# A change to a kernel

A Trainium2 kernel in raw Bass. Each change is traced through the code before it is run; then its result is given, and at the end why.

## The kernel

This version passes the check below. Parts that the changes do not touch are left out, as marked.

~~~python
from contextlib import ExitStack
import concourse.bass as bass
from concourse import mybir
ALU = mybir.AluOpType
ACT = mybir.ActivationFunctionType
F32 = mybir.dt.float32
I32 = mybir.dt.int32
BF16 = mybir.dt.bfloat16
F16 = mybir.dt.float16
AX_X = mybir.AxisListType.X
ds = bass.ds
P = 128
D = 64
T = 8
GE = P * T
W = 40
RING = 3
TWO = 2
NP = 125
BLK = 5
CN = NP * BLK
BC = BLK * D
# ... lines 23 to 25 left out
ROUND = 12582912.0
# ... lines 27 to 32 left out
def steps(eng, count, unroll, body):
    assert count % unroll == 0
    for slot in range(unroll):
        body(slot, slot)
    with eng.Fori(1, count // unroll) as turn:
        for slot in range(unroll):
            body(turn * unroll + slot, slot)
def piped(eng, count, unroll, stages, between=None, alone=None):
    assert count % unroll == 0
    longest = max(lag for lag, _ in stages)
    alone = alone or -(-max(longest, 1) // unroll) * unroll
    def step(c, s):
        for lag, body in stages:
            if not isinstance(c, int) or 0 <= c - lag < count:
                body(c - lag, (s - lag) % unroll)
    for c in range(alone):
        step(c, c % unroll)
    if between:
        between()
    with eng.Fori(alone // unroll, count // unroll) as turn:
        for s in range(unroll):
# ... lines 54 to 59 stand in the diff
    assert alone % unroll == 0 and alone >= longest
    def step(c, s):
        for lag, body in stages:
            if not isinstance(c, int) or 0 <= c - lag < count:
                body(c - lag, (s - lag) % unroll)
    for c in range(alone):
        step(c, c % unroll)
    with eng.Fori(alone // unroll, whole) as turn:
        for s in range(unroll):
            step(turn * unroll + s, s)
    for c in range(whole * unroll, count + longest):
        step(c, c % unroll)
def wait_step(eng, sem, g, each=1):
    if not isinstance(g, int) or g >= 0:
        eng.wait_ge(sem, (g + 1) * each)
def wait_count(eng, sem, n):
    if n > 0:
        eng.wait_ge(sem, n)
def build(nc, x, src, dst, edge_attr, edge_weight, w1, b1, w2, b2, u1, c1, u2, c2, out):
    N = x.shape[0]
    E = src.shape[0]
    NB = N // NP
    CHUNKS = NB // BLK
    FULL = E // GE
    GROUPS = FULL + 1
    OVERLAP = FULL * GE - (E - GE)
    HALF = (GROUPS // 2 + 1, GROUPS // 2 - 1)
# ... lines 87 to 91 left out
    KEYS = NB * WT
    PARAMETERS = 9
    WINDOWS = -(-N // W)
    assert GROUPS % 2 == 0 and HALF[0] % 2 == 0 and max(HALF) <= P and KEYS <= 512
    assert N == NB * NP and NB == CHUNKS * BLK and CHUNKS % 2 == 0 and FULL % RING == 0
    per_group = N * GE / E
    SUMMED = [min(GROUPS, -int(-(CN * (c + 1) + SLACK) // per_group) + 1) for c in range(CHUNKS)]
# ... lines 99 to 111 left out
    adjacency = [nc.dram_tensor(f"adjacency{h}", (HALF[h], P, ROW), F32, kind="Internal").ap() for h in range(2)]
    partial = nc.dram_tensor("partial", (BATCHES, P, COLS), F32, kind="Internal").ap()
    with ExitStack() as ctx:
# ... lines 115 to 118 left out
        def sem(name):
            return ctx.enter_context(nc.semaphore(name))
        x_all = sb("x_all", [NP, NB * D])
# ... lines 122 to 129 left out
        sq = sb("sq", [NP, 2, BC])
        nodes = sb("nodes", [P, 2 * N + W])
        hT = nodes[0:D + 1, 0:N]
        acc1 = nodes[0:D + 1, N:]
        acc2 = nodes[0:D, 0:N + W]
        t_stage = sb("t_stage", [D + 1, 2, CN])
        stage = sb("stage", [P, STAGE * ROW])
        tiles = stage[:, :].rearrange("p (s h c) -> p s h c", s=STAGE, h=NB)
        early = stage[:, 0:10 * GE].rearrange("g (k h e) -> g k h e", k=5, h=2)
        wgt_g = early[:, 0]
        dst_i = early[:, 1].bitcast(I32)
        rel_g = early[:, 1]
        src_i = early[:, 2].bitcast(I32)
        hi_g = early[:, 2]
        src_f = early[:, 3]
# ... lines 145 to 152 left out
        base = sb("base", [P, 2])
# ... lines 154 to 170 left out
        lo_g = rings[:, 0:2 * GE].rearrange("g (h e) -> g h e", h=2)
# ... lines 172 to 182 left out
        def quad(at, n):
            return bld_bf[:, 2 * at:2 * at + 4 * n].rearrange("p (e t) -> p e t", t=4)
        hot_eq = [quad(s * QW, P) for s in range(2)]
        hot_w = [[quad(2 * QW + s * (PARTS * QW + KW) + k * QW, P) for k in range(PARTS)] for s in range(2)]
        hot_key = [bld_bf[:, 2 * at:2 * at + 4 * KEYS].rearrange("p (t c) -> p t c", t=4)
                   for at in (2 * QW + PARTS * QW, 2 * QW + 2 * PARTS * QW + KW)]
# ... lines 189 to 201 left out
        w1a = sb("w1a", [D + 1, D])
# ... lines 203 to 210 left out
        pair = [psum(f"pair{i}", [P, 2, 512]) for i in range(4)]
        ea_bank = pair[0][:, 0, :]
        q_bank = pair[0][:, 1, :]
        sum_bank = pair[1][:, 0, :]
        mid_bank = pair[1][:, 1, :]
        build_bank = [pair[2][:, 0, :], pair[2][:, 1, :], pair[3][:, 0, :]]
        u_bank = [pair[3][:, 1, 0:COLS], pair[3][:, 0, 0:COLS]]
        turn_bank = pair[2][:, 0, 0:D]
        add_bank = pair[2][0:D, 1, 0:2 * W]
        def wide(slot):
            return pair[slot][0:D, :, :].rearrange("f b n -> f (b n)")[:, 0:BLK * P].rearrange(
# ... lines 222 to 229 stand in the diff
        wgt_loaded = sem("wgt_loaded")
        par_loaded = sem("par_loaded")
        consts_set = sem("consts_set")
        iotas_set = sem("iotas_set")
        twice_made = sem("twice_made")
        pool_step = sem("pool_step")
        pe_held = sem("pe_held")
        ones_set = sem("ones_set")
        src_made = sem("src_made")
        hi_made = sem("hi_made")
        lo_made = sem("lo_made")
# ... lines 241 to 279 left out
        t1_made = sem("t1_made")
# ... lines 281 to 327 left out
        def blocks(dram, c):
            return dram[ds(c * CN, CN), :].rearrange("(b p) f -> p b f", p=NP)
        def chunked(t, c):
            return t[:, ds(c * BC, BC)]
        def by_block(ap):
            return ap.rearrange("p (b f) -> p b f", f=D)
# ... lines 334 to 337 left out
        def edge_row(place):
            return E - GE if isinstance(place, int) and place == 0 else (place - 1) * GE
        def first_of(h):
            return h * HALF[0]
        def gathered_wait(eng, g, slot, before):
            turns = -(-(before - slot) // RING) if before else 0
            if isinstance(g, int):
                eng.wait_ge(gathered[slot], (g // RING + 1 + turns) * 16 * T)
            else:
                eng.wait_ge(gathered[slot], ((g - slot) // RING + 1 + turns) * 16 * T)
        def kept_group(g):
# ... lines 349 to 371 stand in the diff
                sp.dma_start(ea_ring[:, slot, :].rearrange("p (t f) -> p t f", f=D),
                             rows_of).then_inc(ea_loaded[slot], 16)
# ... lines 374 to 380 stand in the diff
                skip = ready_for(g // 2) * BLK * GC
                sp.wait_ge(tile_kept, (g + 1) * T)
                dram, at = kept_group(g)
                sp.dma_start(dram[at, :, skip:ROW], stage[:, g % STAGE * ROW + skip:(g % STAGE + 1) * ROW]
                             ).then_inc(adj_stored[g % STAGE], 16)
            def store_partial(b):
                n = direct_upto(b)
                sp.wait_ge(direct_kept, n)
                sp.dma_start(partial[b, :, :], s_stage[:, n % 2, :]).then_inc(s_stored[n % 2], 16)
            def load_partial(b):
                n = direct_upto(b) - 1
                if n >= SLOTS:
                    sp.wait_ge(piece_used, FIRST_PIECE[b - SLOTS + 1])
                sp.dma_start(s_back[:, n % SLOTS, :], partial[b, :, :]).then_inc(s_loaded[n % SLOTS], 16)
            def load_piece(b, n, low, high):
                slot = n % PIECES
                if n >= PIECES:
                    sp.wait_ge(piece_used, n - PIECES + 1)
                width = (high - low) * BLK * GC
                dram, at = kept_group(2 * b)
                sp.dma_start(piece[:, slot, 0:2 * width].rearrange("p (g w) -> p g w", g=2),
                             dram[at:at + 2, :, low * BLK * GC:high * BLK * GC].rearrange("g p w -> p g w")).then_inc(piece_loaded[slot], 16)
            def store_out(c, slot):
                wait_step(sp, out_staged, c)
                sp.dma_start(blocks(out, c), by_block(chunked(x_all, c))).then_inc(out_stored[slot], 16)
# ... lines 406 to 417 left out
            def fast_end():
                sp.wait_ge(direct_kept, direct_upto(BATCHES - 1))
                for s in range(STAGE):
                    sp.wait_ge(adj_stored[s], 16 * len(range(s, GROUPS, STAGE)))
                for s in range(2):
                    n = direct_upto(BATCHES - 1)
                    sp.wait_ge(s_stored[s], 16 * sum(i % 2 == s for i in range(1, n + 1)))
# ... lines 425 to 435 left out
            def store_t2(c, slot):
                wait_step(sp, h2_staged, c)
                sp.dma_start(blocks(table2, c), by_block(chunked(row_all, c))).then_inc(t2_stored[slot], 16)
            sp.wait_ge(fast_made, 2)
            fast = sp.value_load(fast_i[0:1, 0:1], min_val=0, max_val=1)
            with sp.If(fast > 0):
                fast_groups()
                fast_end()
            with sp.Else():
                steps(sp, GROUPS, TWO, load_ea)
                steps(sp, CHUNKS, 2, store_t2)
                for s in range(2):
                    sp.wait_ge(t2_stored[s], 16 * CHUNKS // 2)
                steps(sp, CHUNKS, 2, store_out)
            for s in range(2):
                sp.wait_ge(t1_stored[s], 16 * CHUNKS // 2)
                sp.wait_ge(out_stored[s], 16 * CHUNKS // 2)
        @block.gpsimd
        def _(pool):
            pool.memset(eps[:, :], 1e-5).then_inc(consts_set, 1)
            pool.memset(ones[:, :], 1.0).then_inc(consts_set, 1)
# ... lines 457 to 459 left out
            pool.affine_select(out=ident[:, :], in_=ident[:, :], compare_op=ALU.not_equal, fill=1.0, base=0,
                               pattern=[[-1, P]], channel_multiplier=1).then_inc(consts_set, 1)
            pool.iota(iota[:, :], [[1, 2 * W]], base=0, channel_multiplier=0,
                      allow_small_or_imprecise_dtypes=True).then_inc(consts_set, 1)
            pool.memset(bad[:, :], 0.0).then_inc(consts_set, 1)
            pool.memset(t_stage[:, :, :], 1.0).then_inc(consts_set, 1)
            pool.dma_start(w1a[0:D, :], w1[0:D, :]).then_inc(w1_loaded, 16)
            pool.dma_start(w1a[D:D + 1, :], b1.rearrange("(o f) -> o f", o=1)).then_inc(w1_loaded, 16)
            for to, of in ((w1b2[0:D, 0:D], w1[D:2 * D, :]),
                           (w1b2[D:P, D:P], w1[D:2 * D, :]), (w2b[0:D, :], w2),
                           (w2b[D:D + 1, :], b2.rearrange("(o f) -> o f", o=1)),
                           (u1a[0:D, :], u1[0:D, :]), (u1b[:, :], u1[D:2 * D, :]), (u2_s[0:D, :], u2),
                           (u1a[D:D + 1, :], c1.rearrange("(o f) -> o f", o=1)),
                           (u2_s[D:D + 1, :], c2.rearrange("(o f) -> o f", o=1))):
                pool.dma_start(to, of).then_inc(par_loaded, 16)
            for t in (t_base, t_max, t_min):
                pool.memset(t[:, :, :], 0.0).then_inc(consts_set, 1)
            pool.memset(base[:, :], 0.0).then_inc(consts_set, 1)
            pool.iota(least[:, :], [[HALF[0], 2]], base=-1, channel_multiplier=1,
                      allow_small_or_imprecise_dtypes=True).then_inc(consts_set, 1)
# ... lines 480 to 516 stand in the diff
                        out=rows[:, slot, t, :], out_offset=None, in_=table,
                        in_offset=bass.IndirectOffsetOnAxis(ap=idx[:, g, t:t + 1], axis=0),
                    ).then_inc(gathered[slot], 16)
            def gather1(g):
                if g >= RING:
                    pool.wait_ge(pre_made, g - RING + 1)
                gather(table1, g, g % RING)
            def gather2(g):
                if g >= RING:
                    pool.wait_ge(group_done, GROUPS + g - RING + 1)
# ... lines 527 to 533 stand in the diff
            for g in range(GROUPS):
                gather1(g)
            pool.wait_ge(pre_made, GROUPS)
            pool.wait_ge(fast_made, 2)
            fast = pool.value_load(fast_i[0:1, 0:1], min_val=0, max_val=1)
            with pool.If(fast > 0):
                pool.nop()
            with pool.Else():
                for s in range(2):
                    pool.wait_ge(t2_stored[s], 16 * CHUNKS // 2)
                for g in range(GROUPS):
                    gather2(g)
        @block.scalar
        def _(act):
            def square(n):
                def body(c, slot):
                    wait_step(act, ln_cent, c + (n - 1) * CHUNKS)
                    act.activation(sq[:, slot, :], chunked(cent, c), ACT.Square).then_inc(ln_sq, 1)
                return body
            def root(n):
                def body(c, slot):
                    wait_step(act, ln_var, c + (n - 1) * CHUNKS)
# ... lines 556 to 567 stand in the diff
                wait_step(act, t1_made, c)
                act.copy(chunked(row_all, c), tall(slot)).then_inc(t1_staged, 1)
            def keep(j, to):
                h, q = j // 2 % 2, j % 2
                g0, n = first_of(h), HALF[h]
                act.wait_ge(table_turned, j + 1)
                act.copy(to[:, g0:g0 + n, 4 * q:4 * q + 4].rearrange("p g t -> p t g"),
                         pair[3][:, j % 2, :].rearrange("p (t g) -> p t g", g=P)[:, :, 0:n]).then_inc(kept_act, 1)
# ... lines 576 to 582 stand in the diff
                keep(j, wgt)
            act.wait_ge(base_turned, 2)
            for h in range(2):
                last = act.copy(base_row[:, first_of(h):first_of(h) + HALF[h]],
                                pair[3][0:1, 1, h * P:h * P + HALF[h]])
            last.then_inc(base_made, 1)
            for h in range(2):
                b0, n = first_of(h) // 2, HALF[h] // 2
                act.wait_ge(cols_turned, h + 1)
                turned = pair[2][:, h, 0:HALF[h]].rearrange("c (b o) -> c b o", o=2)
                for o in range(2):
                    last = act.copy(node_off[o * D:(o + 1) * D, b0:b0 + n], turned[o * D:(o + 1) * D, :, o])
            last.then_inc(cols_kept, 1)
            def keep_eaT(g, slot, bank):
                wait_step(act, ea_turned, g)
                wait_step(act, q_made, g - TWO)
                act.copy(eaT[:, slot, :, :].rearrange("p a e -> p (a e)"), bank).then_inc(eaT_kept, 1)
# ... lines 600 to 603 left out
            def keep_tile(g, t):
# ... lines 605 to 609 left out
                act.copy(tiles[:, g % STAGE, :, t * WT:(t + 1) * WT],
                         build_bank[i % 3][:, 0:KEYS].rearrange("p (h w) -> p h w", w=WT)).then_inc(tile_kept, 1)
            def keep_partial(b):
# ... lines 613 to 616 left out
                act.copy(s_stage[:, n % 2, :], u_bank[0]).then_inc(direct_kept, 1)
            def relu_g(c, half):
                cols = (0, SPLIT * NP) if half == 0 else (SPLIT * NP, CN)
                act.wait_ge(g_made, 2 * c + half + 1)
                wait_count(act, up_made, c)
                act.activation(t_stage[0:D, 0, cols[0]:cols[1]], mid_bank[0:D, 0:cols[1] - cols[0]],
                               ACT.Relu).then_inc(g_staged, 1)
            def clear_sums(c):
                last = N + W if c == CHUNKS - 1 else (c + 1) * CN
                act.wait_ge(g_made, 2 * c + 2)
                act.activation(acc2[:, c * CN:last], ones[0:D, 0:1].to_broadcast([D, last - c * CN]), ACT.Copy,
                               scale=0.0).then_inc(acc2_cleared, 1)
            def fast_groups():
# ... lines 630 to 632 left out
                for s in range(GROUPS + 6):
# ... lines 634 to 645 left out
                    for c in range(CHUNKS):
# ... lines 647 to 652 left out
                        if s == SUMMED[c] + 3:
                            square(2)(c, 0)
                        if s == SUMMED[c] + 4:
                            root(2)(c, 0)
            def keep_u(b):
# ... lines 658 to 661 left out
                act.copy(u_side[:, b % 2, :].rearrange("p (g c) -> p g c", g=2)[:, :, 0:GC],
                         u_bank[b % 2].rearrange("p (g c) -> p g c", g=2)).then_inc(u_kept, 1)
            def keep_turned(b):
                act.wait_ge(u_turned, b + 1)
                wait_count(act, f_made, b - 1)
                act.copy(u_turn[:, b % 2, :], turn_bank).then_inc(u_turn_kept, 1)
# ... lines 668 to 673 left out
            def stage_g(c, slot):
                wait_step(act, g_made, c)
                wait_step(act, up_made, c - 2)
                act.activation(t_stage[0:D, slot, :].rearrange("f (b n) -> f b n", n=NP),
                               wide(slot)[:, :, 0:NP], ACT.Relu).then_inc(g_staged, 1)
            def stage_a(c, slot):
                wait_step(act, a_turned, c - 2)
                act.copy(t_stage[0:D, slot, :], acc2[:, ds(c * CN, CN)]).then_inc(a_staged, 1)
# ... lines 682 to 688 left out
            with act.Else():
# ... lines 690 to 692 left out
                piped(act, CHUNKS, 2, ((0, stage_g), (2, root(2)), (1, square(2))))
# ... lines 694 to 697 left out
                steps(act, CHUNKS, 2, stage_a)
        @block.tensor
        def _(pe):
            def hold():
                pe.sem_inc(pe_held, 1)
            pe.wait_ge(consts_set, 6)
            def turn_half(j):
                h, q = j // 2 % 2, j % 2
                n = HALF[h]
                of = (src_f, lo_g, wgt_g, key_g, rel_g)[j // 4]
                for t in range(4 * q, 4 * q + 4):
                    last = pe.transpose(pair[3][:, j % 2, (t % 4) * P:(t % 4) * P + n],
                                        of[0:n, h, t * P:(t + 1) * P], ident[0:n, 0:n])
                last.then_inc(table_turned, 1)
            def turn_sources():
                for j in range(4):
                    pe.wait_ge(src_made, j // 2 + 1)
                    if j >= 2:
                        pe.wait_ge(kept_act, j - 1)
                    turn_half(j)
            def turn_h(c, slot):
                wait_step(pe, h_staged, c)
                wait_step(pe, hT_staged, c - 2)
                hold()
                for b in range(BLK):
                    last = pe.transpose(wide(slot)[:, b, 0:NP], h_stage[:, slot, b * D:(b + 1) * D],
                                        ident[0:NP, 0:NP])
                last.then_inc(h_turned, 1)
# ... lines 726 to 744 stand in the diff
            pe.transpose(pair[3][0:D, 0, 0:D + 1], w2b[:, :], ident[0:D + 1, 0:D + 1]).then_inc(w2_turned, 1)
            pe.wait_ge(w2_kept, 1)
            pe.matmul(pair[3][0:D + 1, 1, 0:D], w2bT[:, :], u1b[:, :], start=True, stop=True).then_inc(w2u_made, 1)
            pe.wait_ge(w2u_kept, 1)
            pe.wait_ge(bad_made, 3)
            pe.matmul(pair[3][:, 0, 0:2 * T + 2], ones[:, :], bad[:, :], start=True, stop=True).then_inc(bad_summed, 1)
            pe.wait_ge(cols_made, 1)
            pe.wait_ge(t1_staged, CHUNKS)
            for h in range(2):
                n = HALF[h]
                pe.transpose(pair[2][:, h, 0:n], t_cols[0:n, h, :], ident[0:n, 0:n]).then_inc(cols_turned, 1)
            pe.wait_ge(base_set, 1)
            for h in range(2):
                pe.transpose(pair[3][0:1, 1, h * P:h * P + HALF[h]], base[0:HALF[h], h:h + 1],
                             ident[0:HALF[h], 0:HALF[h]]).then_inc(base_turned, 1)
# ... lines 760 to 770 left out
            pe.wait_ge(ones_set, 1)
            pe.wait_ge(consts_set, 15)
            pe.wait_ge(fast_made, 2)
            fast = pe.value_load(fast_i[0:1, 0:1], min_val=0, max_val=1)
            def turn_ea(g, slot, bank):
                pe.wait_ge(ea_loaded[slot], g // TWO * 16 + 16) if isinstance(g, int) else \
                    pe.wait_ge(ea_loaded[slot], (g - slot) // TWO * 16 + 16)
                for a in range(T // 2):
                    last = pe.transpose(bank[:, a * P:(a + 1) * P],
                                        ea_ring[:, slot, a * P:(a + 1) * P], ident[:, :])
                last.then_inc(ea_turned, 1)
            def make_q(g, slot, bank):
                wait_step(pe, eaT_kept, g)
                for a in range(T // 2):
                    last = pe.matmul(bank[:, a * P:(a + 1) * P], eaT[:, slot, a, :], w1b2[:, :],
                                     start=True, stop=True)
                last.then_inc(q_made, 1)
            def segment(out, lhs, slot, hot_slot, m):
                for t in range(T):
                    last = pe.matmul(out[0:m, 0:W], lhs[:, slot, t, 0:m], hot[:, hot_slot, t, :],
                                     start=(t == 0), stop=(t == T - 1))
                return last
# ... lines 793 to 797 left out
            def build_tile(g, t):
# ... lines 799 to 803 left out
                for k in range(PARTS):
                    last = pe.matmul(build_bank[i % 3][:, 0:KEYS], hot_w[q % 2][k][:, :, u], hot_key[q % 2][:, u, :],
                                     start=(k == 0), stop=(k == PARTS - 1))
                last.then_inc(tile_built, 1)
            def direct(b, half):
                many = ready_for(b) * BLK
                low, high = (0, many // 2) if half == 0 else (many // 2, many)
# ... lines 811 to 815 left out
                for h in range(low, high):
                    last = pe.matmul(half_of(u_bank[0], h), h2[:, h * D:(h + 1) * D], tiles[0:NP, slot:slot + 2, h, :],
                                     start=(h < 2), stop=(h >= many - 2))
                if half == 1:
                    last.then_inc(direct_done, 1)
            def make_g(c, half):
                cols = (0, SPLIT * NP) if half == 0 else (SPLIT * NP, CN)
# ... lines 823 to 827 left out
                for w, of in ((u1a, hT), (w2u, acc1)):
                    last = pe.matmul(mid_bank[0:D, 0:cols[1] - cols[0]], w[:, :],
                                     of[:, c * CN + cols[0]:c * CN + cols[1]], start=(w is u1a), stop=(w is w2u))
                last.then_inc(g_made, 1)
            def make_up(c):
                pe.wait_ge(g_staged, 2 * c + 2)
                for b in range(BLK):
                    last = pe.matmul(mid_bank[0:NP, b * D:(b + 1) * D], t_stage[:, 0, b * NP:(b + 1) * NP],
                                     u2_s[:, :], start=True, stop=True)
                last.then_inc(up_made, 1)
# ... lines 838 to 867 left out
            def multiply(b):
# ... lines 869 to 875 left out
                for i, (low, high) in enumerate(pieces(b)):
# ... lines 877 to 883 left out
                    for h in range(low * BLK, high * BLK):
                        last = pe.matmul(half_of(bank, h), h2[:, h * D:(h + 1) * D], held[:, :, h - low * BLK, :],
                                         start=(not begun and h < 2), stop=(h >= NB - 2))
                    last.then_inc(piece_used, 1)
# ... lines 888 to 897 left out
            def turn_sums(c):
                pe.wait_ge(acc2_added, 2 * (LAST_BATCH[c] + 1))
                wait_count(pe, out_staged, c)
                for b in range(BLK):
                    n0 = c * CN + b * NP
                    last = pe.transpose(mid_bank[0:NP, b * D:(b + 1) * D], acc2[:, n0:n0 + NP], ident[0:D, 0:D])
                last.then_inc(a_turned, 1)
# ... lines 905 to 936 left out
            def slow_g(c, slot):
                wait_step(pe, g_staged, c - 2)
                for b0, nb in ((0, 4), (4, 1)):
                    for w, of in ((u1a, hT), (w2u, acc1)):
                        last = pe.matmul(wide(slot)[:, b0:b0 + nb, 0:NP], w[:, :],
                                         of[:, ds(c * CN + b0 * NP, nb * NP)].rearrange("f (b n) -> f b n", n=NP),
                                         start=(w is u1a), stop=(w is w2u))
                last.then_inc(g_made, 1)
            def slow_up(c, slot):
                wait_step(pe, g_staged, c)
                wait_step(pe, x1_made, c - 2)
                for b in range(BLK):
                    last = pe.matmul(tall(slot)[:, b * D:(b + 1) * D], t_stage[:, slot, b * NP:(b + 1) * NP],
                                     u2_s[:, :], start=True, stop=True)
                last.then_inc(up_made, 1)
            def slow_out(c, slot):
# ... lines 953 to 955 left out
                for b in range(BLK):
                    last = pe.transpose(tall(slot)[:, b * D:(b + 1) * D], t_stage[0:D, slot, b * NP:(b + 1) * NP],
                                        ident[0:D, 0:D])
                last.then_inc(a_turned, 1)
# ... lines 960 to 962 left out
            with pe.Else():
                in_turns(pe, GROUPS, TWO, ((3, slow1), (0, slow_turn), (1, slow_q)), ALONE)
                pe.wait_ge(turn_made, 1)
                piped(pe, CHUNKS, 2, ((0, slow_g), (1, slow_up)))
                steps(pe, FULL, RING, slow2)
                slow2(FULL, 0)
                steps(pe, CHUNKS, 2, slow_out)
        @block.vector
        def _(dve):
            def centre(n):
                def body(c, slot):
                    k = c + (n - 1) * CHUNKS
                    dve.tensor_reduce(of_chunk(row_sum, c), by_block(chunked(x_all, c)), AX_X,
                                      ALU.add).then_inc(ln_sum, 1)
                    wait_step(dve, ln_sum, k)
                    dve.tensor_scalar(of_chunk(mean, c), of_chunk(row_sum, c), 1.0 / D, None,
                                      ALU.mult).then_inc(ln_mean, 1)
                    wait_step(dve, ln_mean, k)
                    dve.tensor_tensor(by_block(chunked(cent, c)), by_block(chunked(x_all, c)),
                                      spread(of_chunk(mean, c), D), ALU.subtract).then_inc(ln_cent, 1)
                return body
            def variance(n):
                def body(c, slot):
                    wait_step(dve, ln_sq, c + (n - 1) * CHUNKS)
                    dve.tensor_reduce(of_chunk(var, c), by_block(sq[:, slot, :]), AX_X, ALU.add).then_inc(ln_var, 1)
                return body
            def normalise(n, c, to, staged):
                k = c + (n - 1) * CHUNKS
                wait_step(dve, ln_std, k)
                dve.reciprocal(of_chunk(rstd, c), of_chunk(std, c)).then_inc(ln_rstd, 1)
                wait_step(dve, ln_rstd, k)
                dve.scalar_tensor_tensor(out=by_block(to), in0=by_block(chunked(cent, c)), scalar=0.0,
                                         in1=spread(of_chunk(rstd, c), D), op0=ALU.max,
                                         op1=ALU.mult).then_inc(staged, 1)
# ... lines 997 to 1009 stand in the diff
                dve.tensor_copy(base[0:n, h:h + 1], dst_i[0:n, h, 0:1]).then_inc(base_begun, 1)
            for h in range(2):
                n = HALF[h]
                dve.wait_ge(t_base_made, h + 1)
                dve.tensor_tensor(tiled(key_g[0:n, h, :]), tiled(dst_i[0:n, h, :]), spread(t_base[0:n, h, :], P),
                                  ALU.subtract).then_inc(t_rel_made, 1)
            for h in range(2):
                n = HALF[h]
                dve.wait_ge(t_rel_made, h + 1)
                dve.tensor_reduce(t_max[0:n, h, :], tiled(key_g[0:n, h, :]), AX_X, ALU.max).then_inc(t_range_made, 1)
                dve.tensor_reduce(t_min[0:n, h, :], tiled(key_g[0:n, h, :]), AX_X, ALU.min).then_inc(t_range_made, 1)
            dve.wait_ge(base_begun, 2)
            for h in range(2):
                dve.tensor_scalar(t_off[:, h, :], t_base[:, h, :], base[:, h:h + 1], None,
                                  ALU.subtract).then_inc(t_off_made, 1)
            dve.tensor_scalar(least[:, :], least[:, :], per_group, SLACK - 1.0, ALU.mult,
                              ALU.subtract).then_inc(least_made, 1)
# ... lines 1027 to 1029 left out
            dve.tensor_tensor(t_end[:, :, :], t_off[:, :, :], t_max[:, :, :], ALU.add).then_inc(t_off_made, 1)
            dve.wait_ge(t_bad_made, 1)
            dve.scalar_tensor_tensor(out=t_bad[:, :, :], in0=t_max[:, :, :], scalar=WT - 0.5, in1=t_bad[:, :, :],
                                     op0=ALU.is_gt, op1=ALU.add).then_inc(t_bad_made, 1)
            for h in range(2):
                for o in range(2):
                    dve.tensor_tensor(t_cols[:, h, o * D:o * D + GC].rearrange("g (t w) -> g t w", w=WT),
                                      spread(t_off[:, h, :], WT),
                                      col_off[:, o, :].rearrange("g (t w) -> g t w", w=WT),
                                      ALU.add)
            dve.nop().then_inc(cols_made, 1)
            dve.wait_ge(t_bad_made, 2)
            dve.scalar_tensor_tensor(out=t_bad[:, :, :], in0=t_off[:, :, :], scalar=0.0, in1=t_bad[:, :, :],
                                     op0=ALU.is_lt, op1=ALU.add).then_inc(t_bad_made, 1)
            dve.wait_ge(least_made, 1)
            for h in range(2):
                n = HALF[h]
                dve.tensor_tensor(bad[0:n, 2 * T + h:2 * T + h + 1], base[0:n, h:h + 1], least[0:n, h:h + 1],
                                  ALU.is_lt).then_inc(bad_made, 1)
            dve.wait_ge(t_bad_made, 3)
            dve.wait_ge(t_off_made, 3)
# ... lines 1051 to 1056 stand in the diff
                dve.scalar_tensor_tensor(out=key_g[0:n, h, :], in0=hi_g[0:n, h, :], scalar=float(WT),
                                         in1=key_g[0:n, h, :], op0=ALU.mult, op1=ALU.add
                                         ).then_inc(key_masked if h else key_made, 1)
                if h == 0:
                    dve.wait_ge(key_made, 1)
                    dve.memset(key_g[0:1, 0, 0:OVERLAP], FAR).then_inc(key_masked, 1)
            dve.wait_ge(w2_turned, 1)
            dve.tensor_copy(w2bT[:, :], pair[3][0:D, 0, 0:D + 1]).then_inc(w2_kept, 1)
            dve.wait_ge(w2u_made, 1)
            dve.tensor_copy(w2u[:, :], pair[3][0:D + 1, 1, 0:D]).then_inc(w2u_kept, 1)
            dve.wait_ge(bad_summed, 1)
            dve.tensor_reduce(bad_all[:, :], pair[3][:, 0, 0:2 * T + 2], AX_X, ALU.add).then_inc(bad_counted, 1)
# ... lines 1069 to 1072 left out
            dve.tensor_scalar(base[:, :], base[:, :], fast_f[:, :], None, ALU.mult).then_inc(base_set, 1)
            dve.tensor_tensor(twice[:, :], ident[:, 0:D], ident[:, D:P], ALU.add).then_inc(twice_made, 1)
            dve.wait_ge(base_set, 1)
            for h in range(2):
                n = HALF[h]
                dve.tensor_scalar(rel_g[0:n, h, :], dst_i[0:n, h, :], base[0:n, h:h + 1], None,
                                  ALU.subtract).then_inc(rel_masked if h else rel_made, 1)
# ... lines 1080 to 1082 left out
            def keep(j, to):
                h, q = j // 2 % 2, j % 2
                g0, n = first_of(h), HALF[h]
                dve.wait_ge(table_turned, j + 1)
                dve.tensor_copy(to[:, g0:g0 + n, 4 * q:4 * q + 4].rearrange("p g t -> p t g"),
# ... lines 1088 to 1095 left out
            dve.tensor_tensor(w_left, wgt, part[0][:, :, :], ALU.subtract).then_inc(w_split, 1)
# ... lines 1097 to 1099 left out
            dve.tensor_tensor(w_left, w_left, part[1][:, :, :], ALU.subtract).then_inc(w_split, 1)
# ... lines 1101 to 1106 left out
            dve.wait_ge(consts_set, 15)
# ... lines 1108 to 1113 left out
            def at_group(table, g):
                return table[:, g, :] if isinstance(g, int) else table[:, ds(g, 1), :].rearrange("p o t -> p (o t)")
            def add_product(g, place, bank):
# ... lines 1117 to 1120 left out
                dve.tensor_tensor(pre[:, slot, :, :], rows[:, place % RING, :, :],
                                  bank.rearrange("p (t f) -> p t f", f=D), ALU.add).then_inc(pre_made, 1)
# ... lines 1123 to 1126 left out
            def add_sums(g):
# ... lines 1128 to 1131 left out
                dve.tensor_tensor(to, to, sum_bank[0:D + 1, 0:W], ALU.add).then_inc(acc_added, 1)
            def make_quad(q):
# ... lines 1134 to 1140 left out
                for k in range(PARTS):
                    last = dve.tensor_tensor(hot_w[q % 2][k], hot_eq[q % 2], over(part[k][:, g, t:t + 4], P), ALU.mult)
                last.then_inc(quad_made, 1)
            def add_up(c, up):
                wait_step(dve, up_made, c)
                dve.tensor_tensor(chunked(x_all, c), chunked(x_all, c), up, ALU.add).then_inc(x1_made, 1)
                wait_step(dve, x1_made, c)
            def stage_h2(c, slot):
                normalise(2, c, chunked(row_all, c), h2_staged)
            def fast_groups():
                make_quad(0)
                make_quad(1)
                for s in range(GROUPS + 6):
# ... lines 1154 to 1161 left out
                    for c in range(CHUNKS):
                        if s == SUMMED[c] + 3:
                            add_up(c, mid_bank[0:NP, 0:BC])
                            centre(2)(c, 0)
                        if s == SUMMED[c] + 4:
                            variance(2)(c, 0)
                        if s == SUMMED[c] + 5:
                            stage_h2(c, 0)
            def put(b):
                for o in range(2):
# ... lines 1172 to 1176 left out
                    dve.tensor_tensor(to, to, add_bank[:, o * W:(o + 1) * W], ALU.add).then_inc(acc2_added, 1)
            def fast_end():
# ... lines 1179 to 1181 left out
                for i in range(BATCHES + 4):
# ... lines 1183 to 1188 left out
                    for c in range(CHUNKS):
                        if i == LAST_BATCH[c] + 3:
                            dve.wait_ge(a_turned, c + 1)
                            dve.tensor_tensor(chunked(x_all, c), chunked(x_all, c), mid_bank[0:NP, 0:BC],
                                              ALU.add).then_inc(out_staged, 1)
            def windows(acc, m, g, done, weigh):
                n0 = (g + done) * WINDOWS
                dve.tensor_copy(key_now[:, :], at_group(rel, g)).then_inc(key_moved, 1)
                moved0 = (g + done) * (WINDOWS + 1)
                with dve.Fori(0, WINDOWS) as k:
# ... lines 1199 to 1201 left out
                    dve.wait_ge(whot_made, n0 + k + 1)
                    if weigh:
                        dve.tensor_tensor(hot[:, 0, :, :], hot[:, 0, :, :], over_window(at_group(wgt, g)),
                                          ALU.mult).then_inc(whot_weighed, 1)
                    dve.tensor_scalar(key_now[:, :], key_now[:, :], -float(W), None,
                                      ALU.add).then_inc(key_moved, 1)
                    dve.wait_ge(wseg_made, n0 + k + 1)
                    to = acc[:, ds(k * W, W)]
                    dve.tensor_tensor(to, to, pair[3][0:m, 0, 0:W], ALU.add).then_inc(wacc_added, 1)
                    dve.wait_ge(wacc_added, n0 + k + 1)
# ... lines 1212 to 1218 left out
            def slow_up(c, slot):
                add_up(c, tall(slot))
            def slow_out(c, slot):
                wait_step(dve, a_turned, c)
                dve.tensor_tensor(chunked(x_all, c), chunked(x_all, c), tall(slot),
                                  ALU.add).then_inc(out_staged, 1)
# ... lines 1225 to 1227 left out
            with dve.Else():
                in_turns(dve, GROUPS, TWO * RING, ((3, slow1),), ALONE)
                dve.nop().then_inc(turn_made, 1)
                piped(dve, CHUNKS, 2, ((2, variance(2)), (1, slow_up), (1, centre(2)), (2, stage_h2)), alone=4)
                dve.wait_ge(acc2_cleared, 1)
                steps(dve, FULL, RING, slow2)
                slow2(FULL, 0)
                dve.nop().then_inc(turn_made, 1)
                steps(dve, CHUNKS, 2, slow_out)
_INS = ['x', 'src', 'dst', 'edge_attr_64', 'edge_weight', 'L0_gnn_W1', 'L0_gnn_b1', 'L0_gnn_W2', 'L0_gnn_b2',
# ... lines 1238 to 1254 left out
~~~

## The check

Each version is built for the chip and then run in the instruction-level simulator with its race detector on. The run must end, and the outputs must be finite and agree with the reference within bounds. A version can fail by a data race, a semaphore race, a deadlock, NaN or inf, wrong values, a read of memory that it has not written, or a refusal by the build. The simulator fills memory that was never written with NaN and refuses most reads of bytes that still belong to an earlier tile.

## Change 1, to the kernel above

~~~diff
--- before.py
+++ after.py
@@ -54,6 +54,13 @@
             step(turn * unroll + s, s)
     for c in range(count, count + longest):
         step(c, c % unroll)
+def unrolled(count, stages, at, between):
+    for c in range(count + max(lag for lag, _ in stages)):
+        if c == at:
+            between()
+        for lag, body in stages:
+            if 0 <= c - lag < count:
+                body(c - lag, (c - lag) % 2)
 def in_turns(eng, count, unroll, stages, alone):
     longest = max(lag for lag, _ in stages)
     whole = count // unroll
@@ -222,8 +229,7 @@
                 "f (b n) -> f b n", n=P)
         def tall(slot):
             return pair[2][0:NP, slot, 0:BC]
-        x_begun = sem("x_begun")
-        x_loaded = sem("x_loaded")
+        x_loaded = [sem(f"x_loaded{c}") for c in range(CHUNKS)]
         w1_loaded = sem("w1_loaded")
         src_loaded = sem("src_loaded")
         dst_loaded = sem("dst_loaded")
@@ -349,23 +355,22 @@
             return (adjacency[0], g) if g < HALF[0] else (adjacency[1], g - HALF[0])
         def half_of(bank, i):
             return bank[i % 2 * D:(i % 2 + 1) * D, :]
+        def load_x(eng, c):
+            eng.dma_start(by_block(chunked(x_all, c)), blocks(x, c)).then_inc(x_loaded[c], 16)
+        def load_groups(eng, tile, dram, loaded):
+            split = (HALF[0] - 1) * GE
+            for h, g0, n, start in ((0, 1, HALF[0] - 1, 0), (1, 0, HALF[1], split)):
+                many = n // 16 * 16
+                of = dram[start:start + n * GE].rearrange("(g e) -> g e", e=GE)
+                eng.dma_start(tile[g0:g0 + many, h, :], of[0:many, :]).then_inc(loaded, 16)
+                eng.dma_start(tile[g0 + many:g0 + n, h, :], of[many:n, :]).then_inc(loaded, 16)
+            eng.dma_start(tile[0:1, 0, :], dram[E - GE:E].rearrange("(o e) -> o e", o=1)).then_inc(loaded, 16)
         block = ctx.enter_context(nc.Block())
         @block.sync
         def _(sp):
             for c in range(0, CHUNKS, 2):
-                sp.dma_start(by_block(x_all[:, c * BC:(c + 2) * BC]),
-                             x[c * CN:(c + 2) * CN, :].rearrange("(b p) f -> p b f", p=NP)
-                             ).then_inc(x_loaded if c else x_begun, 16)
-            def load_groups(tile, dram, loaded):
-                sp.dma_start(tile[0:1, 0, :], dram[E - GE:E].rearrange("(o e) -> o e", o=1)).then_inc(loaded, 16)
-                split = (HALF[0] - 1) * GE
-                sp.dma_start(tile[1:HALF[0], 0, :],
-                             dram[0:split].rearrange("(g e) -> g e", e=GE)).then_inc(loaded, 16)
-                sp.dma_start(tile[0:HALF[1], 1, :],
-                             dram[split:FULL * GE].rearrange("(g e) -> g e", e=GE)).then_inc(loaded, 16)
-            load_groups(src_i, src, src_loaded)
-            load_groups(dst_i, dst, dst_loaded)
-            load_groups(wgt_g, edge_weight, wgt_loaded)
+                load_x(sp, c)
+            load_groups(sp, dst_i, dst, dst_loaded)
             def load_ea(g, slot):
                 wait_step(sp, ea_turned, g - TWO)
                 rows_of = edge_attr[ds(edge_row(g), GE), :].rearrange("(t p) f -> p t f", p=P)
@@ -374,7 +379,8 @@
             def store_t1(c, slot):
                 wait_step(sp, t1_staged, c)
                 sp.dma_start(blocks(table1, c), by_block(chunked(row_all, c))).then_inc(t1_stored[slot], 16)
-            steps(sp, CHUNKS, 2, store_t1)
+            for c in range(CHUNKS):
+                store_t1(c, c % 2)
             for s in range(2):
                 sp.wait_ge(t1_stored[s], 16 * CHUNKS // 2)
             def store_adjacency(g):
@@ -480,37 +486,32 @@
             pool.memset(t_cols[:, :, :], FAR).then_inc(consts_set, 1)
             pool.iota(col_off[:, :, :], [[W, 2], [0, T], [1, WT]], base=0, channel_multiplier=0,
                       allow_small_or_imprecise_dtypes=True).then_inc(consts_set, 1)
-            pool.wait_ge(src_loaded, 48)
-            for h in range(2):
-                n = HALF[h]
-                pool.tensor_copy(src_f[0:n, h, :], src_i[0:n, h, :]).then_inc(src_made, 1)
-            for h in range(2):
-                n = HALF[h]
-                pool.wait_ge(src_made, h + 1)
-                pool.tensor_scalar(hi_g[0:n, h, :], src_f[0:n, h, :], (NP - 1) / 2.0, 1.0 / NP, ALU.subtract,
-                                   ALU.mult).then_inc(hi_made, 1)
-            for h in range(2):
-                n = HALF[h]
-                pool.wait_ge(hi_made, h + 1)
-                pool.tensor_scalar(hi_g[0:n, h, :], hi_g[0:n, h, :], ROUND, None, ALU.add).then_inc(hi_made, 1)
-            for h in range(2):
-                n = HALF[h]
-                pool.wait_ge(hi_made, h + 3)
-                pool.tensor_scalar(hi_g[0:n, h, :], hi_g[0:n, h, :], -ROUND, None, ALU.add).then_inc(hi_made, 1)
-            for h in range(2):
-                n = HALF[h]
-                pool.wait_ge(hi_made, h + 5)
-                pool.tensor_scalar(lo_g[0:n, h, :], hi_g[0:n, h, :], -float(NP), None, ALU.mult).then_inc(lo_made, 1)
-            for h in range(2):
-                n = HALF[h]
-                pool.wait_ge(lo_made, h + 1)
-                pool.tensor_tensor(lo_g[0:n, h, :], lo_g[0:n, h, :], src_f[0:n, h, :], ALU.add).then_inc(lo_made, 1)
+            pool.wait_ge(consts_set, 12)
+            pool.memset(hT[D:D + 1, :], 1.0).then_inc(ones_set, 1)
+            pool.wait_ge(ones_set, 1)
             pool.memset(acc1[:, :], 0.0).then_inc(consts_set, 1)
             pool.memset(hid[:, :, :, D:D + 1], 1.0).then_inc(consts_set, 1)
             pool.iota(iota_key[:, :], [[1, KEYS]], base=0, channel_multiplier=0,
                       allow_small_or_imprecise_dtypes=True).then_inc(iotas_set, 1)
             pool.iota(iota_lo[:, :, :], [[1, P], [0, 4]], base=0, channel_multiplier=0,
                       allow_small_or_imprecise_dtypes=True).then_inc(iotas_set, 1)
+            pool.wait_ge(src_loaded, 80)
+            for h in range(2):
+                n = HALF[h]
+                pool.tensor_copy(src_f[0:n, h, :], src_i[0:n, h, :]).then_inc(src_made, 1)
+            for h in range(2):
+                n = HALF[h]
+                pool.wait_ge(src_made, h + 1)
+                pool.tensor_scalar(hi_g[0:n, h, :], src_f[0:n, h, :], (NP - 1) / 2.0, 1.0 / NP, ALU.subtract,
+                                   ALU.mult).then_inc(hi_made, 1)
+            for h in range(2):
+                n = HALF[h]
+                pool.wait_ge(hi_made, h + 1)
+                pool.tensor_scalar(hi_g[0:n, h, :], hi_g[0:n, h, :], ROUND, None, ALU.add).then_inc(hi_made, 1)
+            for h in range(2):
+                n = HALF[h]
+                pool.wait_ge(hi_made, h + 3)
+                pool.tensor_scalar(hi_g[0:n, h, :], hi_g[0:n, h, :], -ROUND, None, ALU.add).then_inc(hi_made, 1)
             def gather(table, g, slot):
                 for t in range(T):
                     pool.indirect_dma_start(
@@ -527,7 +528,7 @@
                 gather(table2, g, g % RING)
             pool.wait_ge(consts_set, 15)
             pool.wait_ge(iotas_set, 2)
-            pool.memset(hT[D:D + 1, :], 1.0).then_inc(ones_set, 1)
+            pool.wait_ge(ones_set, 1)
             pool.wait_ge(kept_act, 4)
             for s in range(2):
                 pool.wait_ge(t1_stored[s], 16 * CHUNKS // 2)
@@ -556,12 +557,14 @@
                     act.activation(of_chunk(std, c), of_chunk(var, c), ACT.Sqrt, bias=eps[0:NP, :],
                                    scale=1.0 / D).then_inc(ln_std, 1)
                 return body
+            load_groups(act, src_i, src, src_loaded)
+            for c in range(1, CHUNKS, 2):
+                load_x(act, c)
+            load_groups(act, wgt_g, edge_weight, wgt_loaded)
             act.wait_ge(consts_set, 1)
             act.activation(fast_f[0:NP, :], eps[0:NP, :], ACT.Sqrt)
             def stage_hT(c, slot):
                 wait_step(act, h_turned, c)
-                wait_step(act, t1_made, c - 2)
-                act.copy(t_stage[0:D, slot, :].rearrange("f (b n) -> f b n", n=NP), wide(slot)[:, :, 0:NP])
                 act.copy(hT[0:D, ds(c * CN, CN)].rearrange("f (b n) -> f b n", n=NP),
                          wide(slot)[:, :, 0:NP]).then_inc(hT_staged, 1)
             def stage_t1(c, slot):
@@ -576,7 +579,7 @@
             def keep_sources():
                 for j in range(4):
                     keep(j, idx)
-            piped(act, CHUNKS, 2, ((1, root(1)), (0, square(1)), (2, stage_hT), (3, stage_t1)), keep_sources, 8)
+            unrolled(CHUNKS, ((1, root(1)), (0, square(1)), (2, stage_hT), (3, stage_t1)), 6, keep_sources)
             for j in range(4, 8):
                 keep(j, lo)
             for j in range(8, 12):
@@ -726,19 +729,21 @@
             def make_t1(c, slot):
                 wait_step(pe, hT_staged, c)
                 wait_step(pe, t1_staged, c - 2)
-                if isinstance(c, int) and c == 0:
+                if c == 0:
                     pe.wait_ge(w1_loaded, 32)
+                    pe.wait_ge(ones_set, 1)
                 for b in range(BLK):
-                    last = pe.matmul(tall(slot)[:, b * D:(b + 1) * D], t_stage[:, slot, b * NP:(b + 1) * NP],
-                                     w1a[:, :], start=True, stop=True)
+                    n0 = c * CN + b * NP
+                    last = pe.matmul(tall(slot)[:, b * D:(b + 1) * D], hT[:, n0:n0 + NP], w1a[:, :],
+                                     start=True, stop=True)
                 last.then_inc(t1_made, 1)
-            piped(pe, CHUNKS, 2, ((0, turn_h), (1, make_t1)), turn_sources, 6)
+            unrolled(CHUNKS, ((0, turn_h), (1, make_t1)), 4, turn_sources)
             for j in range(4, 12):
                 pe.wait_ge(kept_act, j - 1)
                 if j < 8:
-                    pe.wait_ge(lo_made, 3 + (j - 4) // 2)
+                    pe.wait_ge(lo_made, 1 + (j - 4) // 2)
                 else:
-                    pe.wait_ge(wgt_loaded, 48)
+                    pe.wait_ge(wgt_loaded, 80)
                 turn_half(j)
             pe.wait_ge(kept_act, 12)
             pe.wait_ge(par_loaded, 16 * PARAMETERS)
@@ -997,13 +1002,14 @@
             def stage_h(c, slot):
                 wait_step(dve, h_turned, c - 2)
                 normalise(1, c, h_stage[:, slot, :], h_staged)
-            dve.wait_ge(x_begun, 16)
-            piped(dve, CHUNKS, 2, ((1, variance(1)), (0, centre(1)), (1, stage_h)),
-                  lambda: dve.wait_ge(x_loaded, 16 * (CHUNKS // 2 - 1)))
+            def centre_x(c, slot):
+                dve.wait_ge(x_loaded[c], 16)
+                centre(1)(c, slot)
+            unrolled(CHUNKS, ((1, variance(1)), (0, centre_x), (1, stage_h)), 0, lambda: None)
             def tiled(ap):
                 return ap.rearrange("g (t e) -> g t e", t=T)
             dve.wait_ge(consts_set, 12)
-            dve.wait_ge(dst_loaded, 48)
+            dve.wait_ge(dst_loaded, 80)
             for h in range(2):
                 n = HALF[h]
                 dve.tensor_copy(t_base[0:n, h, :], tiled(dst_i[0:n, h, :])[:, :, 0]).then_inc(t_base_made, 1)
@@ -1051,6 +1057,11 @@
             dve.scalar_tensor_tensor(out=bad[:, 0:2 * T].rearrange("g (h t) -> g h t", t=T), in0=t_end[:, :, :],
                                      scalar=W - 0.5, in1=t_bad[:, :, :], op0=ALU.is_gt,
                                      op1=ALU.add).then_inc(bad_made, 1)
+            for h in range(2):
+                n = HALF[h]
+                dve.wait_ge(hi_made, 5 + h)
+                dve.scalar_tensor_tensor(out=lo_g[0:n, h, :], in0=hi_g[0:n, h, :], scalar=-float(NP),
+                                         in1=src_f[0:n, h, :], op0=ALU.mult, op1=ALU.add).then_inc(lo_made, 1)
             for h in range(2):
                 n = HALF[h]
                 dve.wait_ge(hi_made, 5 + h)
~~~

### Trace

1. The hunks in order.
- New helper `unrolled`: a static pipeline with slot `(c - lag) % 2`.
- `x_begun` and `x_loaded` become one `x_loaded[c]` per chunk.
- `load_x` and `load_groups` take an engine. `load_groups` issues 5 DMAs in place of 3. SP loads the even chunks of `x_all` and `dst_i`.
- `store_t1` runs in a static loop.
- Pool: the `hT[D:D + 1, :]` memset moves up, behind `consts_set` 12. The `src_f` and `hi_g` chain moves down and waits for `src_loaded` 80. The two `lo_g` stages leave.
- Pool: the old memset place becomes `wait_ge(ones_set, 1)`.
- ACT issues the loads of `src_i`, the odd `x` chunks and `wgt_g`. `stage_hT` loses the `t1_made` wait and the `t_stage` copy.
- ACT: `unrolled` with `keep_sources` at step 6.
- PE: `make_t1` reads `hT` and waits for `ones_set`; `turn_sources` at step 4; waits on `lo_made` 1 and 2, `wgt_loaded` 80.
- DVE: `centre_x` waits for `x_loaded[c]`; `dst_loaded` 80.
- DVE: one `scalar_tensor_tensor` per half writes `lo_g`.

2. Shapes. N and E are not printed. The asserts give HALF[0] even and GROUPS even. With GROUPS = 2k, HALF = (k + 1, k - 1), so k is odd, HALF[0] - 1 = k is odd and HALF[1] is even. For h = 0, n = k is odd, so `of[many:n, :]` is never empty. For h = 1 the remainder DMA is empty only if HALF[1] is a multiple of 16, and the `many` DMA is empty only if n < 16. The printed lines do not give these values.

3. Coverage of `load_groups`. Half 0 writes partitions 1 to HALF[0] - 1 from `dram[0:split]`, and partition 0 from `dram[E - GE:E]`. Half 1 writes partitions 0 to HALF[1] - 1 from `split` to `split + HALF[1] * GE`. That end is (k + k - 1)·GE = (GROUPS - 1)·GE = FULL·GE, the old upper bound. The five destinations are disjoint. The count is 5 × 16 = 80, and the three consumers wait for 80: pool on `src_loaded`, DVE on `dst_loaded`, PE on `wgt_loaded`. Only the full sum is waited for, so no partial count meets a wait. No cast occurs between the int32 views and the sources, so ACT's queue may issue these loads.

4. `x_loaded[c]` receives one DMA each, of `blocks(x, c)` into `chunked(x_all, c)`, and `centre_x` waits for 16 before the reduce of chunk c. SP covers c = 0, 2, 4 and so on; ACT covers c = 1, 3, 5, before its first wait. The semaphore count grows by CHUNKS - 2; the total cannot be formed because many declarations are left out.

5. Is `pool.wait_ge(consts_set, 12)` sound? Printed increments before it: `eps`, `ones`, `ident`, `iota`, `bad`, `t_stage` (6), three `t_*` memsets (9), `base`, `least`, `t_cols`, `col_off` (13). The passing code waits for 15 after `acc1` and `hid`, and 13 + 2 = 15, so the count agrees and lines 457 to 459 add none. The wait for 12 is reachable, and all increments come from one engine. The memset is followed by `wait_ge(ones_set, 1)`, then `acc1[:, :]`, which is `nodes[0:D + 1, N:]`, disjoint from `hT` columns 0 to N. The total stays 15.

6. `make_t1` now reads `hT[:, n0:n0 + NP]`, shape [65, 125], against `w1a` [65, 64], into `tall(slot)` [125, 64]. Rows 0 to 63 of chunk c come from `stage_hT`, closed by `wait_step(pe, hT_staged, c)`. Row 64 is the ones row, closed by `pe.wait_ge(ones_set, 1)` at c = 0. Pool reaches that memset without waiting on any other engine, so no cycle forms. For b = 4, columns end at c·625 + 625, inside the chunk. ACT writes chunk c + 1 of `hT` meanwhile, at other columns.

7. The removed `wait_step(act, t1_made, c - 2)` guarded the reuse of `t_stage[slot]`, which `stage_hT` no longer writes. `wide(slot)` reuse stays guarded by `wait_step(pe, hT_staged, c - 2)` in `turn_h`; `tall(slot)` reuse by `t1_staged` c - 2. The ones row of `t_stage` comes from pool's memset, and later writers touch only `0:D`.

8. Deadlock among the new step positions? PE step s runs `turn_h(s)`, `make_t1(s - 1)`. ACT step s runs `root(s - 1)`, `square(s)`, `stage_hT(s - 2)`, `stage_t1(s - 3)`. PE enters `turn_sources` after step 3, having done `turn_h(3)` and `make_t1(2)`. It blocks at j = 2 for `kept_act` 1, which ACT gives at step 6. ACT's step 5 needs `h_turned` for chunk 3 and `t1_made` for chunk 2: both are done. It also needs `ln_cent` of chunk 5 and `ln_var` of chunk 4. DVE's `centre_x(5)` at step 5 follows `stage_h(3)` at step 4, which waits for `h_turned` of chunk 1. All are met, so ACT reaches step 6 and the four `keep` calls alternate with `turn_half`. PE's step 3 needs `h_staged` 3, from `root(3)` at ACT step 4, and `t1_staged` 0 from ACT step 3, both earlier. The hook runs only if `at` lies in the range: 6 < CHUNKS + 3 and 4 < CHUNKS + 1, so CHUNKS ≥ 4. The old `alone` of 8 on ACT stood against a loop end of CHUNKS, which fits that size.

9. Slots. The old `(s - lag) % unroll` with unroll 2 equals `(c - lag) % 2`; chunk 0 takes slot 0 and the last, odd chunk slot 1. The static `store_t1(c, c % 2)` issues the same DMAs as `steps`.

10. `lo_g`. The value is hi·(-125) + src, as before; these are small integers, exact in fp32. Reads: `hi_made` 5 + h is the last pool stage of half h (increments 1-2, 3-4, 5-6), which follows `src_made` through pool's waits, so `src_f` is written too. Both inputs start at partition 0. `lo_made` now counts 1, 2; PE waits for 1 at j = 4, 5 (h = 0) and 2 at j = 6, 7 (h = 1). These match `h = j // 2 % 2`.

11. Does the later `lo_made` close a cycle? DVE reaches it after its layer-norm loop, which waits for `turn_h` inside PE's loop and for ACT's `ln_sq` and `ln_std`, and after `consts_set` 12, `dst_loaded`, `hi_made` and its own steps. PE's j loop then ends, and `w2_turned`, which DVE awaits afterwards, follows. The order holds.

12. Aliases. `lo_g` is `rings[:, 0:2 * GE]`. Pool used to write it before its gathers; DVE now does. Pool waits only for `kept_act` 4 and `t1_stored` before `gather1`. `t1_stored` complete does not imply PE has turned `lo_g`, in either version, but the write itself was earlier ordered by pool. If `rows` or another ring shares those bytes, the order matters; most of lines 145 to 182 are left out. The consumption of `lo_g` by PE is still ordered before `kept_act` 12. `rel_g` overwrites `dst_i` and `hi_g` overwrites `src_i` with unchanged waits.

13. Weighing. No printed line shows a race, a miscount or a cycle. Open points rest on unprinted values: an empty remainder DMA, the semaphore total, the layout of `rings`. The riskiest new access is the matmul read of `hT` row 64 and chunk c, closed by `pe.wait_ge(ones_set, 1)` and `wait_step(pe, hT_staged, c)`. The forecast is a pass.

Verdict before the run: it passes the check (chance of passing: 77 in 100).

### Result

The version failed with a data race.

~~~text
RaceCondition: Serialization hazard (Pool instruction with Q7 core 4 writing SBUF partitions 64-79 then Pool instruction with Q7 core 0 writing SBUF partitions 64-79): the earlier instruction is Pool instruction #31 and engine Pool is only synchronized with Pool instructions through #30 when the current instruction issues; two Q7 cores both reading, or both writing, the same 16 SBUF partitions at the same time can corrupt data and hang the Pool engine (seen on trn2 hardware). Make the Pool engine wait for the earlier instruction's completion before it issues the current one.
Earlier instruction:
I-2054 :  PL Iota out=[dt.float32@col_off_set:[[112, 128], [1, 112]]] pattern=[[40, 2], [0, 8], [1, 7]] base=0 channel_multiplier=0  update:S[consts_set]++1
Current instruction:
I-2056 :  PL Memset wait:S[consts_set]>=12 out=[dt.float32@nodes_set+802560:[[12540, 1], [1, 6250]]] mode=Const constant=1065353216  update:S[ones_set]++1
~~~

## Trying a fix

The message reports two Pool instructions on partitions 64-79. The earlier is the iota into `col_off`, whose 128 partitions start at 0, so core 4 serves 64-79. The later is the memset of `hT[D:D + 1, :]`, which starts at partition 64. Cores are counted from the operand's start, so core 0 serves it.

The printed increments of `consts_set` run `eps` to `t_stage` (6), `t_base`, `t_max`, `t_min` (9), `base`, `least`, `t_cols` (12) and `col_off` (13). Change 1 moved the memset up behind `pool.wait_ge(consts_set, 12)`, which leaves exactly #31, the iota, uncounted. The old place waited for 15 and for both iotas.

The repair must count the thirteenth increment, so the new wait becomes 13. Moving the memset back would undo the early ones row. Its other side already holds: `pool.wait_ge(ones_set, 1)` precedes the `acc1` memset. No other printed Pool compute operand starts past partition 0.

~~~diff
--- before.py
+++ after.py
@@ -487,5 +487,5 @@
             pool.iota(col_off[:, :, :], [[W, 2], [0, T], [1, WT]], base=0, channel_multiplier=0,
                       allow_small_or_imprecise_dtypes=True).then_inc(consts_set, 1)
-            pool.wait_ge(consts_set, 12)
+            pool.wait_ge(consts_set, 13)
             pool.memset(hT[D:D + 1, :], 1.0).then_inc(ones_set, 1)
             pool.wait_ge(ones_set, 1)
~~~

With 13 counted, the iota into `col_off` is complete before the memset issues. All thirteen increments come earlier on Pool, and the next one, from `acc1`, comes after the wait, so neither a deadlock nor a semaphore race arises. No space or total changes. The remaining risk is a second fault behind this one, most likely in `lo_g`, now written by DVE inside `rings`, whose full layout is left out. A pass is expected. Chance of passing: 84 in 100.

The patched version passed the check.

The pass confirms that waiting for 13 removes the reported hazard and that no second fault stops the check; the patched version was not run on a chip. The patch cures the fault and keeps the whole change. It gives up only the overlap of the `col_off` iota with the ones-row memset. Issuing that iota after `pool.wait_ge(ones_set, 1)` would be another place to mend, untested.

## Why change 1 failed

The deciding rule comes from the message: two Q7 cores must not both write, or both read, the same 16 partitions at once. Here the tensors differ and the rule still holds. The Trainium skill, "GPSIMD Engine Reference", says consecutive Pool instructions are no barrier between cores. Before the change, `pool.wait_ge(consts_set, 15)` and `pool.wait_ge(iotas_set, 2)` stood in front of this memset and covered the earlier iotas. The message reports corruption and hangs on trn2 hardware.

The trace in hindsight. Step 5 held both numbers: it counted 13 increments before a wait for 12, a count the message bears out. It then said "The wait for 12 is reachable, and all increments come from one engine". It tested only for deadlock and assumed that one engine orders its own instructions. It never asked what the wait was for. Its "disjoint from `hT` columns 0 to N" is true, but it compares the bytes of `acc1`, which `wait_ge(ones_set, 1)` already orders; the rule goes by partitions, and `col_off` was never compared with the memset. The waits for 15 and `iotas_set` 2 that the moved memset left behind were not listed, and step 12's "Pool waits only for `kept_act` 4 and `t1_stored` before `gather1`" is false: those two waits and `ones_set` 1 stand there too. Step 13's "No printed line shows a race" is therefore false. It also named the wrong access as the riskiest: the fault lay in Pool's write of `hT` row 64, not in the matmul's read of it. The open point of step 12 on `lo_g` was not the fault; the patched version keeps those lines and passes the check, which settles nothing about the chip.

To carry over. When Pool compute instructions are moved and their operands start at different partitions, such as a one-row memset at partition 64 beside an iota at partition 0, work out which Q7 core serves each group of 16 partitions. Where two different cores would both write, or both read, one group, count the semaphore increments and check that a wait covers the completion of the earlier instruction before the later one issues, even if the tensors differ.
